# A change to a kernel

A Trainium2 kernel in Tile for eight cores. Each change is traced through the code before it is run; then its result is given, and at the end why.

## The reference

~~~python
import numpy as np
import jax
import jax.numpy as jnp
def _softmax(x, axis=-1):
    return jax.nn.softmax(x, axis=axis)
def _gelu(x):
    return jax.nn.gelu(x, approximate=True)
def _silu(x):
    return jax.nn.silu(x)
def _sigmoid(x):
    return jax.nn.sigmoid(x)
def _layernorm(x, axis=-1, eps=1e-05):
    m = jnp.mean(x, axis=axis, keepdims=True)
    v = jnp.var(x, axis=axis, keepdims=True)
    return (x - m) / jnp.sqrt(v + eps)
def _scatter_add(tgt, idx, src, axis=0):
    return tgt.at[idx].add(src)
def _segment_sum(src, seg, n):
    return jax.ops.segment_sum(src, seg, n)
kernel_name = 'mk_prb_d1_jaxref_r4_2e98cc'
def setup_float32(seed: int=0):
    np.random.seed(seed)
    _w = jnp.asarray
    def _L0_attn_setup():
        import jax, jax.numpy as jnp
        import numpy as np
        import math
        DIM_EMB = 256
        KSQRT = math.sqrt(DIM_EMB)
        key = jax.random.key(0)
        ks = jax.random.split(key, 7)
        b, t, e, d = (4, 1024, DIM_EMB, 256)
        s = 1.0 / math.sqrt(e)
        return {'x': jax.random.normal(ks[0], (b, t, e), dtype=jnp.float32), 'Wq': jax.random.normal(ks[1], (d, e), dtype=jnp.float32) * s, 'bq': jax.random.normal(ks[2], (d,), dtype=jnp.float32) * s, 'Wk': jax.random.normal(ks[3], (d, e), dtype=jnp.float32) * s, 'bk': jax.random.normal(ks[4], (d,), dtype=jnp.float32) * s, 'Wv': jax.random.normal(ks[5], (d, e), dtype=jnp.float32) * s, 'bv': jax.random.normal(ks[6], (d,), dtype=jnp.float32) * s}
    _L0_attn_in = _L0_attn_setup()
    def _L0_ffn_setup():
        import jax, jax.numpy as jnp
        import numpy as np
        DIM = 256
        MOE_HID = 128
        SHARED_HID = 512
        N_EXPERTS = 16
        TOP_K = 2
        NORM_TOPK_PROB = True
        key = jax.random.key(0)
        ks = jax.random.split(key, 9)
        s = 0.02
        x = jax.random.normal(ks[0], (2, 256, DIM), dtype=jnp.float32)
        Wg = jax.random.normal(ks[1], (N_EXPERTS, DIM), dtype=jnp.float32) * s
        We_gate = jax.random.normal(ks[2], (N_EXPERTS, MOE_HID, DIM), dtype=jnp.float32) * s
        We_up = jax.random.normal(ks[3], (N_EXPERTS, MOE_HID, DIM), dtype=jnp.float32) * s
        We_down = jax.random.normal(ks[4], (N_EXPERTS, DIM, MOE_HID), dtype=jnp.float32) * s
        Ws_gate = jax.random.normal(ks[5], (SHARED_HID, DIM), dtype=jnp.float32) * s
        Ws_up = jax.random.normal(ks[6], (SHARED_HID, DIM), dtype=jnp.float32) * s
        Ws_down = jax.random.normal(ks[7], (DIM, SHARED_HID), dtype=jnp.float32) * s
        Wsg = jax.random.normal(ks[8], (1, DIM), dtype=jnp.float32) * s
        return {'x': x, 'Wg': Wg, 'We_gate': We_gate, 'We_up': We_up, 'We_down': We_down, 'Ws_gate': Ws_gate, 'Ws_up': Ws_up, 'Ws_down': Ws_down, 'Wsg': Wsg}
    _L0_ffn_in = _L0_ffn_setup()
    _d = {'L0_attn_x': _L0_attn_in['x'], 'L0_attn_Wq': _L0_attn_in['Wq'], 'L0_attn_bq': _L0_attn_in['bq'], 'L0_attn_Wk': _L0_attn_in['Wk'], 'L0_attn_bk': _L0_attn_in['bk'], 'L0_attn_Wv': _L0_attn_in['Wv'], 'L0_attn_bv': _L0_attn_in['bv'], 'L0_ffn_Wg': _L0_ffn_in['Wg'], 'L0_ffn_We_gate': _L0_ffn_in['We_gate'], 'L0_ffn_We_up': _L0_ffn_in['We_up'], 'L0_ffn_We_down': _L0_ffn_in['We_down'], 'L0_ffn_Ws_gate': _L0_ffn_in['Ws_gate'], 'L0_ffn_Ws_up': _L0_ffn_in['Ws_up'], 'L0_ffn_Ws_down': _L0_ffn_in['Ws_down'], 'L0_ffn_Wsg': _L0_ffn_in['Wsg']}
    _x0 = _d['L0_attn_x']
    _d['L0_attn_x'] = jax.random.normal(jax.random.fold_in(jax.random.key(0), 1), (4, 1024, 256), dtype=_x0.dtype)
    del _x0
    return _d
def reference_float32(L0_attn_x, L0_attn_Wq, L0_attn_bq, L0_attn_Wk, L0_attn_bk, L0_attn_Wv, L0_attn_bv, L0_ffn_Wg, L0_ffn_We_gate, L0_ffn_We_up, L0_ffn_We_down, L0_ffn_Ws_gate, L0_ffn_Ws_up, L0_ffn_Ws_down, L0_ffn_Wsg):
    def _L0_attn_ref(x, Wq, bq, Wk, bk, Wv, bv):
        import jax, jax.numpy as jnp
        import numpy as np
        import math
        DIM_EMB = 256
        KSQRT = math.sqrt(DIM_EMB)
        q = jnp.einsum('bte,de->btd', x, Wq) + bq
        k = jnp.einsum('bte,de->btd', x, Wk) + bk
        v = jnp.einsum('bte,de->btd', x, Wv) + bv
        dot = jnp.einsum('bqd,bkd->bqk', q, k) / KSQRT
        p = jax.nn.softmax(dot, axis=-1)
        z = jnp.einsum('bqk,bkd->bqd', p, v)
        return z
    def _L0_ffn_ref(x, Wg, We_gate, We_up, We_down, Ws_gate, Ws_up, Ws_down, Wsg):
        import jax, jax.numpy as jnp
        import numpy as np
        DIM = 256
        MOE_HID = 128
        SHARED_HID = 512
        N_EXPERTS = 16
        TOP_K = 2
        NORM_TOPK_PROB = True
        B, S, D = x.shape
        xt = x.reshape(-1, D)
        gates = jax.nn.softmax(xt @ Wg.T, axis=-1)
        scores, inds = jax.lax.top_k(gates, TOP_K)
        if NORM_TOPK_PROB:
            scores = scores / jnp.sum(scores, axis=-1, keepdims=True)
        g = jnp.einsum('td,ehd->teh', xt, We_gate)
        u = jnp.einsum('td,ehd->teh', xt, We_up)
        h = jax.nn.silu(g) * u
        y_all = jnp.einsum('teh,edh->ted', h, We_down)
        y_sel = jnp.take_along_axis(y_all, inds[:, :, None], axis=1)
        y = jnp.sum(y_sel * scores[:, :, None], axis=1)
        shared = jax.nn.silu(xt @ Ws_gate.T) * (xt @ Ws_up.T) @ Ws_down.T
        y = y + jax.nn.sigmoid(xt @ Wsg.T) * shared
        return y.reshape(B, S, D)
    x = L0_attn_x
    xn = _layernorm(x, axis=-1)
    x = x + _L0_attn_ref(xn, L0_attn_Wq, L0_attn_bq, L0_attn_Wk, L0_attn_bk, L0_attn_Wv, L0_attn_bv) + _L0_ffn_ref(xn, L0_ffn_Wg, L0_ffn_We_gate, L0_ffn_We_up, L0_ffn_We_down, L0_ffn_Ws_gate, L0_ffn_Ws_up, L0_ffn_Ws_down, L0_ffn_Wsg)
    return x
_drawn_inputs = setup_float32
def setup_float32(seed=0):
    import zlib
    import numpy as np
    out = dict(_drawn_inputs(seed))
    spreads = {}
    factors = {'L0_attn_bq': 47.474,
     'L0_attn_bk': 64.0,
     'L0_ffn_Wg': 7.174,
     'L0_ffn_We_gate': 6.738,
     'L0_ffn_We_up': 6.659,
     'L0_ffn_We_down': 6.641,
     'L0_ffn_Ws_gate': 4.715,
     'L0_ffn_Ws_up': 4.671,
     'L0_ffn_Ws_down': 4.686,
     'L0_ffn_Wsg': 8.0,
     'L0_attn_Wq': 3.081,
     'L0_attn_Wk': 2.711,
     'L0_attn_bv': 3.711}
    for name, (base, spread) in spreads.items():
        noise = np.random.default_rng([zlib.crc32(name.encode()), seed]).standard_normal(out[name].shape)
        drawn = base * np.exp(spread * noise) if base else spread * noise
        out[name] = jnp.asarray(drawn.astype(out[name].dtype))
    for name, factor in factors.items():
        out[name] = (out[name] * factor).astype(out[name].dtype)
    return out
def setup_inputs():
    return {k: jnp.asarray(v).astype(jnp.bfloat16) for k, v in setup_float32(0).items()}
def reference(**inputs):
    out = reference_float32(**{k: v.astype(jnp.float32) for k, v in inputs.items()})
    return jax.tree.map(lambda v: v.astype(jnp.bfloat16), out)
~~~

## The kernel

This version passes the check below.

~~~python
from concourse import mybir
import concourse.bass as bass
from concourse.replica_groups import logical_to_physical_core_id, CoreAddress
from concourse.libnrt import get_dma_mask_from_physical
BF = mybir.dt.bfloat16
F32 = mybir.dt.float32
AF = mybir.ActivationFunctionType
OP = mybir.AluOpType
AX = mybir.AxisListType
ET = mybir.EngineType
GROUPS = [list(range(8))]
ALL = ("core_a", "core_b", "hbm")
NE = 16
CAP = 32
WARM = 5
def input_shard_spec():
    return {
        "L0_attn_x": (("core_a", "core_b"), "hbm", None),
        "L0_ffn_We_gate": (ALL, None, None),
        "L0_ffn_We_up": (ALL, None, None),
        "L0_ffn_We_down": (ALL, None, None),
        "L0_ffn_Ws_gate": (("core_a", "core_b"), "hbm"),
        "L0_ffn_Ws_up": (("core_a", "core_b"), "hbm"),
        "L0_ffn_Ws_down": ("hbm", ("core_a", "core_b")),
    }
def kernel(tc, ins, outs):
    nc = tc.nc
    out = outs[0].rearrange("b t d -> (b t) d").rearrange("(r t p) d -> p r t d", r=8, p=128)
    with (
        tc.tile_pool(name="sb", bufs=1) as sb,
        tc.tile_pool(name="wk", bufs=2) as wk,
        tc.tile_pool(name="ps", bufs=1, space=bass.MemoryType.PSUM) as ps,
        tc.tile_pool(name="dr", bufs=1, space=bass.MemoryType.DRAM) as dr,
    ):
        def big():
            return ps.tile([128, 2, 512], F32, tag="big", name="big", bufs=2)
        def bigb():
            return ps.tile([128, 2, 1024], BF, tag="big", name="bigb", bufs=2)
        bank = [0]
        def one(dt=F32, b=None):
            b = bank[0] if b is None else b
            bank[0] = (b + 1) % 4
            return ps.tile([128, 512 if dt == F32 else 1024], dt, tag=f"one{b}", name=f"one{b}", bufs=1)
        def vcopy(o, i):
            nc.vector.tensor_copy(o, i)
        def acopy(o, i, scale=1.0):
            nc.scalar.activation(o, i, AF.Copy, scale=scale)
        ctx = tc.manual_schedule(engines={ET.PE, ET.Activation, ET.DVE, ET.Pool, ET.SP})
        ctx.__enter__()
        xr = sb.tile([128, 4, 256], BF, name="xr")
        wn = sb.tile([128, 15, 128], BF, name="wn")
        wq = sb.tile([128, 2, 256], BF, name="wq")
        wkk = sb.tile([128, 2, 256], BF, name="wkk")
        wv = sb.tile([128, 2, 256], BF, name="wv")
        wg = sb.tile([17, 256], BF, name="wg")
        bq = sb.tile([128, 2], BF, name="bq")
        bvb = sb.tile([128, 256], BF, name="bvb")
        xin = ins["L0_attn_x"][0].rearrange("(t p) d -> p t d", p=128)
        nc.sync.dma_start(out=xr[:, 0:2, :], in_=xin[:, 0:2, :])
        nc.scalar.dma_start(out=xr[:, 2:4, :], in_=xin[:, 2:4, :])
        nc.scalar.preload_act_table_set("natural_log_exp_and_others")
        nc.sync.dma_start(out=wkk[:], in_=ins["L0_attn_Wk"].rearrange("(k p) e -> p k e", p=128))
        nc.sync.dma_start(out=wq[:], in_=ins["L0_attn_Wq"].rearrange("(k p) e -> p k e", p=128))
        for s0, n in ((0, "L0_ffn_We_gate"), (4, "L0_ffn_We_up")):
            nc.sync.dma_start(out=wn[:, s0:s0 + 4, :].rearrange("p (e k) d -> p e (k d)", e=2),
                              in_=ins[n].rearrange("e h d -> h e d"))
        nc.sync.dma_start(out=wn[:, 8:12, :], in_=ins["L0_ffn_We_down"].rearrange("e (a p) h -> p (e a) h", p=128))
        for s0, n in ((12, "L0_ffn_Ws_gate"), (13, "L0_ffn_Ws_up"), (14, "L0_ffn_Ws_down")):
            nc.sync.dma_start(out=wn[:, s0, :], in_=ins[n][:, :])
        zer = sb.tile([128, 512], BF, name="zer")
        nc.vector.memset(zer[:], 0.0)
        ones = sb.tile([128, 128], BF, name="ones")
        nc.vector.memset(ones[:], 1.0)
        epst = sb.tile([128, 1], F32, name="epst")
        nc.vector.memset(epst[:], 1e-5)
        ident = sb.tile([128, 128], BF, name="ident")
        nc.gpsimd.memset(ident[:], 0.0)
        nc.gpsimd.affine_select(out=ident[:], in_=ident[:], compare_op=OP.not_equal, fill=1.0, base=0,
                                pattern=[[-1, 128]], channel_multiplier=1)
        nc.gpsimd.dma_start(out=wg[0:16, :], in_=ins["L0_ffn_Wg"][:, :])
        nc.gpsimd.dma_start(out=wg[16:17, :], in_=ins["L0_ffn_Wsg"][:, :])
        with nc.allow_non_contiguous_dma(reason="256 bias elements"):
            nc.gpsimd.dma_start(out=bq[:], in_=ins["L0_attn_bq"].rearrange("(k p) -> p k", p=128))
        nc.gpsimd.dma_start(out=wv[:], in_=ins["L0_attn_Wv"].rearrange("(k p) e -> p k e", p=128))
        nc.gpsimd.dma_start(out=bvb[:], in_=ins["L0_attn_bv"][:].partition_broadcast(128))
        xn = [sb.tile([128, 4, 256], BF, name=f"xn{i}") for i in range(2)]
        xnT = [sb.tile([128, 2, 4, 128], BF, name=f"xnT{i}") for i in range(2)]
        xT = [sb.tile([128, 2, 2, 128], BF, name=f"xT{i}") for i in range(2)]
        mine = [sb.tile([128, n, 128], BF, name=f"mine{n}") for n in (8, 7)]
        every = [sb.tile([128, 8, n, 128], BF, name=f"every{n}") for n in (8, 7)]
        cctx = tc.collective(replica_groups=GROUPS, shared_outs=[every[0][:], every[1][:], xn[1][:], xnT[1][:]], sems=4)
        cc = cctx.__enter__()
        tri = sb.tile([128, 128], BF, name="tri")
        nc.gpsimd.memset(tri[:], 0.0)
        nc.gpsimd.affine_select(out=tri[:], in_=tri[:], compare_op=OP.is_ge, fill=1.0, base=0,
                                pattern=[[-1, 128]], channel_multiplier=1)
        neg = sb.tile([128, 128], BF, name="neg")
        nc.gpsimd.memset(neg[:], -1.0 / 256.0)
        cen = sb.tile([128, 128], BF, name="cen")
        nc.gpsimd.tensor_tensor(cen[:], ident[:], neg[:], op=OP.add)
        ioc = sb.tile([128, CAP, NE], BF, name="ioc")
        nc.gpsimd.iota(ioc[:], pattern=[[1, CAP], [0, NE]], base=0, channel_multiplier=0, allow_small_or_imprecise_dtypes=True)
        slot = sb.tile([128, 1], F32, name="slot")
        for b in range(4):
            nc.gpsimd.iota(slot[b * 32:(b + 1) * 32, :], pattern=[[0, 1]], base=0, channel_multiplier=1, allow_small_or_imprecise_dtypes=True)
        ioe = sb.tile([128, NE], F32, name="ioe")
        nc.gpsimd.iota(ioe[:], pattern=[[1, NE]], base=0, channel_multiplier=0, allow_small_or_imprecise_dtypes=True)
        def xnTf(h, m):
            return xnT[h][:, m, :, :].rearrange("p t c -> p (t c)")
        warm = big()[:, 0, :]
        for _ in range(WARM):
            nc.tensor.matmul(warm, lhsT=zer[:, 0:128], rhs=zer[:], start=True, stop=True)
        st = sb.tile([128, 4, 6], F32, name="st")
        mv = sb.tile([128, 4, 2], F32, name="mv")
        lnv = sb.tile([128, 4], F32, name="lnv")
        rstd = sb.tile([128, 4], F32, name="rstd")
        def stats(t0):
            for t in (t0, t0 + 1):
                nc.vector.bn_stats(st[:, t, :], xr[:, t, :])
            for t in (t0, t0 + 1):
                nc.vector.bn_aggr(mv[:, t, :], st[:, t, :])
            nc.scalar.activation(lnv[:, t0:t0 + 2], mv[:, t0:t0 + 2, 1], AF.Ln, bias=epst[:])
            nc.scalar.activation(rstd[:, t0:t0 + 2], lnv[:, t0:t0 + 2], AF.Exp, scale=-0.5)
        def normalise(t0):
            for t in (t0, t0 + 1):
                nc.vector.tensor_scalar(xn[0][:, t, :], xr[:, t, :], mv[:, t, 0:1], rstd[:, t:t + 1],
                                        op0=OP.subtract, op1=OP.mult)
        def transpose_pair(src, dst, t0, evac, tp=None):
            tp = one(BF)[:] if tp is None else tp
            tv = tp[:, 0:512].rearrange("p (k t c) -> p k t c", k=2, t=2)
            for t in range(2):
                for k in range(2):
                    nc.tensor.transpose(tv[:, k, t, :], src[:, t0 + t, k * 128:(k + 1) * 128], ident[:])
            if evac is not None:
                evac(dst[:, :, t0:t0 + 2, :], tv)
        def own_weights(g0, g1, evac, tp):
            tv = tp.rearrange("p (s c) -> p s c", c=128)
            for s in range(g0, g1):
                nc.tensor.transpose(tv[:, s % 8, :], wn[:, s, :], ident[:])
            if evac is not None:
                evac(mine[g0 // 8][:], tv[:, 0:g1 - g0, :])
        stats(0)
        xtp = one(BF, 0)
        transpose_pair(xr, None, 0, None, xtp[:, 0:512])
        stats(2)
        transpose_pair(xr, None, 2, None, xtp[:, 512:1024])
        pa = one()
        for m in range(2):
            for k in range(2):
                nc.tensor.matmul(pa[:, m * 256:(m + 1) * 256], lhsT=wq[:, k, m * 128:(m + 1) * 128], rhs=wkk[:, k, :],
                                 start=(k == 0), stop=(k == 1))
        amat = sb.tile([128, 2, 256], BF, name="amat")
        acopy(amat[:].rearrange("p m e -> p (m e)"), pa[:], scale=1.0 / 16.0)
        normalise(0)
        normalise(2)
        xnp = [one(BF, 3), bigb()]
        transpose_pair(xn[0], xnT[0], 0, vcopy, xnp[0][:])
        pc = one(F32, 2)
        for k in range(2):
            nc.tensor.matmul(pc[:, 64 + k * 32:81 + k * 32], lhsT=wg[:, k * 128:(k + 1) * 128], rhs=ident[0:17, 0:17],
                             start=True, stop=True)
        for m in range(2):
            for k in range(2):
                nc.tensor.matmul(pc[:, m:m + 1], lhsT=wkk[:, k, m * 128:(m + 1) * 128], rhs=bq[:, k:k + 1],
                                 start=(k == 0), stop=(k == 1))
        wgT = sb.tile([128, 2, 17], BF, name="wgT")
        acopy(wgT[:], pc[:, 64:128].rearrange("p (k c) -> p k c", k=2)[:, :, 0:17])
        cvec = sb.tile([128, 2], F32, name="cvec")
        acopy(cvec[:], pc[:, 0:2], scale=1.0 / 16.0)
        transpose_pair(xn[0], xnT[0], 2, vcopy, xnp[1][:, 0, :])
        ownp = bigb()
        own_weights(0, 5, None, ownp[:, 0, :])
        for m in range(2):
            for k in range(2):
                nc.tensor.matmul(pc[:, 128 + m * 32:145 + m * 32], lhsT=(cen if m == k else neg)[:], rhs=wgT[:, k, :],
                                 start=(k == 0), stop=(k == 1))
        acopy(xT[0][:], xtp[:, 0:512].rearrange("p (k t c) -> p k t c", k=2, t=2))
        wgh = sb.tile([128, 2, 2, 17], BF, name="wgh")
        pw = pc[:, 128:192].rearrange("p (k c) -> p k c", k=2)[:, :, 0:17]
        acopy(wgh[:, 0, :, :], pw)
        vcopy(xT[1][:], xtp[:, 512:1024].rearrange("p (k t c) -> p k t c", k=2, t=2))
        nc.vector.tensor_tensor(wgh[:, 1, :, :], pw, wgh[:, 0, :, :], op=OP.subtract)
        for arm in tc.SwitchCoreId([ET.Pool], n=128):
            r = arm.logical % 8
            tgt = logical_to_physical_core_id(arm.logical - r + (r ^ 1), arm.node_id_4)
            ca = CoreAddress.from_physical(tgt)
            m = get_dma_mask_from_physical(arm.pa.phys, tgt)
            cc.remote_dma(xnT[1][:], xnT[0][:], remote_sem=cc.sems[1], pid=ca.pnc, routing_id=ca.rid, dma_engine_mask=m)
            cc.remote_dma(xn[1][:], xn[0][:], remote_sem=cc.sems[2], pid=ca.pnc, routing_id=ca.rid, dma_engine_mask=m)
        cc.wait_inc(cc.sems[1], 16, acquire=[xnT[1][:]])
        cc.wait_inc(cc.sems[2], 16, acquire=[xn[1][:]])
        pl = one(F32, 0)
        qT = sb.tile([128, 2, 512], BF, name="qT")
        for tt in range(2):
            c = slice(tt * 256, (tt + 1) * 256)
            pq = one(F32, (1, 3)[tt])
            for m in range(2):
                for k in range(2):
                    nc.tensor.matmul(pq[:, m * 256:(m + 1) * 256], lhsT=amat[:, k, m * 128:(m + 1) * 128],
                                     rhs=xnTf(0, k)[:, c], start=(k == 0), stop=(k == 1))
            for m in range(2):
                if True:
                    nc.scalar.activation(qT[:, m, c], pq[:, m * 256:(m + 1) * 256], AF.Identity, bias=cvec[:, m:m + 1])
        lgp = pl[:, 0:68].rearrange("p (t e) -> p t e", t=4)
        for t in range(4):
            for i in range(4):
                nc.tensor.matmul(lgp[:, t, :], lhsT=xT[t // 2][:, i % 2, t % 2, :], rhs=wgh[:, i // 2, i % 2, :], start=(i == 0), stop=(i == 3))
        def wgt(e, m):
            return every[0][:, e // 2, (e % 2) * 2 + m, :]
        def wut(e, m):
            return every[0][:, e // 2, 4 + (e % 2) * 2 + m, :]
        def wdt(e):
            b = (e % 2) * 2
            return every[1][:, e // 2, b:b + 2, :]
        nmx = sb.tile([128, 4], F32, name="nmx")
        rs = sb.tile([128, 4], F32, name="rs")
        rinv = sb.tile([128, 4], F32, name="rinv")
        pT = sb.tile([128, 8, 512], BF, name="pT")
        sps, pps = {}, {}
        def scores(t, h):
            if t == 0:
                sps[0, h] = one(F32, (2, 1)[h])[:]
            elif t == 3:
                sps[3, h] = one(F32, 2)[:] if h == 0 else big()
            elif h == 0:
                sps[t] = big()
            o = sps[t][:, h, :] if t in sps else (sps[t, h][:, 0, :] if (t, h) == (3, 1) else sps[t, h])
            for m in range(2):
                nc.tensor.matmul(o, lhsT=qT[:, m, t * 128:(t + 1) * 128], rhs=xnTf(h, m),
                                 start=(m == 0), stop=(m == 1))
        def rowmax(t):
            nc.vector.tensor_reduce(nmx[:, t:t + 1], sps[t][:].rearrange("p h c -> p (h c)"), axis=AX.X, op=OP.max, negate=True)
        nm2 = sb.tile([128, 4, 2], F32, name="nm2")
        def half(t, h):
            return sps[3, 1][:, 0, :] if (t, h) == (3, 1) else sps[t, h]
        def halfmax(t, h):
            nc.vector.tensor_reduce(nm2[:, t, h:h + 1], half(t, h), axis=AX.X, op=OP.max, negate=True)
        def bothmax(t):
            nc.vector.tensor_tensor(nmx[:, t:t + 1], nm2[:, t, 0:1], nm2[:, t, 1:2], op=OP.min)
        rs2 = sb.tile([128, 4, 2], F32, name="rs2")
        def expo(t):
            if t in (0, 3):
                pps[t] = [sb.tile([128, 512], BF, name=f"p{t}{h}") for h in range(2)]
                for h in range(2):
                    nc.scalar.activation(pps[t][h][:], half(t, h), AF.Exp, bias=nmx[:, t:t + 1],
                                         accum_out=rs2[:, t, h:h + 1])
                nc.gpsimd.tensor_tensor(rs[:, t:t + 1], rs2[:, t, 0:1], rs2[:, t, 1:2], op=OP.add)
                return
            pps[t] = wk.tile([128, 1024], BF, name="p", bufs=3)
            nc.scalar.activation(pps[t][:], sps[t][:].rearrange("p h c -> p (h c)"), AF.Exp, bias=nmx[:, t:t + 1],
                                 accum_out=rs[:, t:t + 1])
        def ptrans_mm(t, tp, kts=range(8)):
            tv = tp.rearrange("p (s c) -> p s c", c=128)
            for kt in kts:
                src = pps[t][kt // 4][:, (kt % 4) * 128:(kt % 4 + 1) * 128] if t in (0, 3) else pps[t][:, kt * 128:(kt + 1) * 128]
                nc.tensor.transpose(tv[:, kt, :], src, ident[:])
        def ptrans_evac(t, tp, evac):
            evac(pT[:, :, t * 128:(t + 1) * 128], tp.rearrange("p (s c) -> p s c", c=128))
        mx = sb.tile([128, 4, 8], F32, name="mx")
        ix = sb.tile([128, 4, 8], mybir.dt.uint32, name="ix")
        for t in range(4):
            nc.vector.max(mx[:, t, :], lgp[:, t, 0:16])
        for t in range(4):
            nc.vector.max_index(ix[:, t, :], mx[:, t, :], lgp[:, t, 0:16])
        e2 = sb.tile([128, 2, 4], F32, name="e2")
        nc.vector.tensor_tensor(e2[:, 1, :], lgp[:, :, 16], rstd[:], op=OP.mult)
        ixf = sb.tile([128, 4, 2], F32, name="ixf")
        nc.gpsimd.tensor_copy(ixf[:], ix[:, :, 0:2])
        nc.gpsimd.tensor_tensor(e2[:, 0, :], mx[:, :, 1], mx[:, :, 0], op=OP.subtract)
        nc.gpsimd.tensor_tensor(e2[:, 0, :], e2[:, 0, :], rstd[:], op=OP.mult)
        nc.gpsimd.tensor_scalar(e2[:, 1, :], e2[:, 1, :], -1.0, 80.0, op0=OP.mult, op1=OP.min)
        oh = sb.tile([128, 2, 4, 16], F32, name="oh")
        nc.vector.tensor_tensor(oh[:], ioe[:].unsqueeze(1).unsqueeze(1).to_broadcast([128, 2, 4, 16]),
                                ixf[:].rearrange("p t k -> p k t").unsqueeze(3).to_broadcast([128, 2, 4, 16]), op=OP.is_equal)
        sel = sb.tile([128, 4, 16], BF, name="sel")
        nc.gpsimd.tensor_tensor(sel[:], oh[:, 0, :, :], oh[:, 1, :, :], op=OP.add)
        far = sb.tile([128, 4, 16], F32, name="far")
        nc.gpsimd.tensor_scalar(far[:], sel[:], -1000.0, 1000.0, op0=OP.mult, op1=OP.add)
        own_weights(5, 8, None, ownp[:, 0, :])
        own_weights(8, 15, None, ownp[:, 1, :])
        acopy(mine[0][:], ownp[:, 0, :].rearrange("p (s c) -> p s c", c=128))
        acopy(mine[1][:], ownp[:, 1, 0:896].rearrange("p (s c) -> p s c", c=128))
        scores(0, 0)
        def broadcast(i):
            inc = cc.remote_dma_broadcast_einops(
                every[i][:].rearrange("p r s c -> p r (s c)"), mine[i][:].rearrange("p s c -> p (s c)"),
                remote_sem=cc.sems[(0, 3)[i]], repeat="R p f -> S p R f")
            cc.wait_inc(cc.sems[(0, 3)[i]], inc, acquire=[every[i][:]])
        broadcast(0)
        scores(0, 1)
        scores(1, 0)
        scores(1, 1)
        prk = one(F32, 0)
        nc.tensor.matmul(prk[:, 0:64], lhsT=tri[:], rhs=sel[:].rearrange("p t e -> p (t e)"), start=True, stop=True)
        nc.tensor.matmul(prk[:, 64:128], lhsT=ones[:], rhs=sel[:].rearrange("p t e -> p (t e)"), start=True, stop=True)
        rg = sb.tile([128, 4, 32], BF, name="rg")
        rk, gat = rg[:, :, 0:16], rg[:, :, 16:32]
        inv = sb.tile([128, 2, 4], F32, name="inv")
        xb = sb.tile([128, 4, 256], F32, name="xb")
        w2 = sb.tile([128, 4], F32, name="w2")
        class Disp:
            def __init__(self, tag):
                self.gm = wk.tile([128, 4, CAP, 16], BF, name=tag + "gm", bufs=1)
                self.xgT = wk.tile([128, 2, 16, 4, CAP], BF, name=tag + "xgT", bufs=1)
                self.gT = wk.tile([128, 4, 512], BF, name=tag + "gT", bufs=1)
                self.ysb = wk.tile([128, 4, 4, 256], BF, name=tag + "ysb", bufs=1)
            def onehot(self, t, eng=nc.vector):
                eng.tensor_tensor(self.gm[:, t, :, :], ioc[:], rk[:, t, :].unsqueeze(1).to_broadcast([128, CAP, 16]),
                                        op=OP.is_equal)
            def gather_one(self, t, m, px):
                nc.tensor.matmul(px[:].rearrange("p (e s) -> p e s", e=16), lhsT=xn[0][:, t, m * 128:(m + 1) * 128],
                                 rhs=self.gm[:, t, :, :].rearrange("p s e -> p e s"), start=True, stop=True)
                return px
            def gather_mm(self, t, b):
                self.px = [self.gather_one(t, m, one(F32, b[m])) for m in range(2)]
            def evac(self, t, m, px, evac):
                evac(self.xgT[:, m, :, t, :], px[m][:].rearrange("p (e s) -> p e s", e=16))
            def spread_out(self):
                rT = sb.tile([128, 4, 32], BF, name="rT")
                nc.vector.transpose(rT[:].rearrange("p t c -> p (t c)"), rg[:].rearrange("p t c -> p (t c)"))
                self.by = dr.tile([32, 4, 4, 32], BF, name="by")
                nc.sync.dma_start(out=self.by[:].rearrange("j t b c -> b j t c"), in_=rT[:])
            def spread_in(self):
                self.sp = sb.tile([128, 2, 4, 512], BF, name="sp")
                for i in range(2):
                    src = self.by[i * 16:(i + 1) * 16, :, :, :].rearrange("(g e) t b c -> e g (t b c)", g=4)
                    for e in range(4):
                        nc.sync.dma_start(out=self.sp[e * 32:(e + 1) * 32, i, :, :], in_=src[e].unsqueeze(0).to_broadcast([32, 4, 512]))
            def gates(self, g):
                nc.vector.scalar_tensor_tensor(self.gT[:, g, :], self.sp[:, 0, g, :], slot[:], self.sp[:, 1, g, :],
                                               op0=OP.is_equal, op1=OP.mult)
        dd = Disp("m")
        def gate_weights():
            nc.gpsimd.tensor_tensor(w2[:], inv[:, 0, :], e2[:, 0, :], op=OP.mult)
            for k, w in ((0, inv[:, 0, :]), (1, w2[:])):
                nc.gpsimd.tensor_tensor(oh[:, k, :, :], oh[:, k, :, :], w.unsqueeze(2).to_broadcast([128, 4, 16]), op=OP.mult)
            nc.gpsimd.tensor_tensor(gat, oh[:, 0, :, :], oh[:, 1, :, :], op=OP.add)
        scores(2, 0)
        scores(2, 1)
        halfmax(0, 0)
        halfmax(0, 1)
        bothmax(0)
        nc.scalar.activation(e2[:], e2[:], AF.Exp)
        nc.gpsimd.tensor_scalar(inv[:], e2[:], 1.0, None, op0=OP.add)
        cntf = sb.tile([1, 64], F32, name="cntf")
        acopy(cntf[:], prk[0:1, 64:128])
        expo(0)
        nc.vector.tensor_tensor(rk, prk[:, 0:64].rearrange("p (t e) -> p t e", t=4), far[:], op=OP.add)
        rowmax(1)
        expo(1)
        dd.onehot(0)
        rowmax(2)
        nc.vector.reciprocal(inv[:], inv[:])
        gate_weights()
        tp0 = one(BF, 3)[:]
        ptrans_mm(0, tp0, range(4))
        scores(3, 0)
        ptrans_mm(0, tp0, range(4, 8))
        dd.gather_mm(0, (1, 0))
        px0 = dd.px
        broadcast(1)
        cctx.__exit__(None, None, None)
        dd.onehot(1)
        nc.gpsimd.tensor_tensor(xb[:], xr[:], bvb[:].unsqueeze(1).to_broadcast([128, 4, 256]), op=OP.add)
        ptrans_evac(0, tp0, vcopy)
        dd.evac(0, 0, px0, acopy)
        expo(2)
        dd.evac(0, 1, px0, acopy)
        scores(3, 1)
        tp1 = sps[3, 1][:, 1, :].bitcast(BF)
        ptrans_mm(1, tp1)
        ptrans_evac(1, tp1, vcopy)
        g1 = [dd.gather_one(1, 0, one(F32, 1))]
        halfmax(3, 0)
        halfmax(3, 1)
        bothmax(3)
        dd.spread_out()
        dd.spread_in()
        dd.evac(1, 0, g1, acopy)
        tp2 = one(BF, 3)[:]
        ptrans_mm(2, tp2)
        ptrans_evac(2, tp2, acopy)
        g1.append(dd.gather_one(1, 1, one(F32, 0)))
        expo(3)
        dd.onehot(2)
        dd.evac(1, 1, g1, vcopy)
        dd.onehot(3)
        cnt = sb.tile([1, 1], mybir.dt.int32, name="cnt")
        nc.vector.tensor_reduce(cnt[:], cntf[:], axis=AX.X, op=OP.max)
        yT = sb.tile([128, 2, 512], BF, name="yT")
        o1 = sb.tile([128, 4, 256], F32, name="o1")
        def yhalf(tt, evac):
            py = big()[:, 0, :]
            for m in range(2):
                for kt in range(8):
                    nc.tensor.matmul(py[:, m * 256:(m + 1) * 256], lhsT=xn[kt // 4][:, kt % 4, m * 128:(m + 1) * 128],
                                     rhs=pT[:, kt, tt * 256:(tt + 1) * 256], start=(kt == 0), stop=(kt == 7))
            evac(yT[:, :, tt * 256:(tt + 1) * 256], py.rearrange("p (m c) -> p m c", m=2))
        def zed(t, peek=False):
            pz = one()
            if peek:
                for m in range(2):
                    nc.tensor.matmul(pz[:, 256:260], lhsT=wgt(0, m), rhs=dd.xgT[:, m, 0, :, 0], start=True, stop=True)
            for m in range(2):
                nc.tensor.matmul(pz[:, 0:256], lhsT=yT[:, m, t * 128:(t + 1) * 128], rhs=wvT[:, m, :],
                                 start=(m == 0), stop=(m == 1))
            nc.vector.scalar_tensor_tensor(o1[:, t, :], pz[:, 0:256], rinv[:, t:t + 1], xb[:, t, :],
                                           op0=OP.mult, op1=OP.add)
        yhalf(0, acopy)
        dd.gather_mm(2, (2, 1))
        tp3 = one(BF, 3)[:]
        ptrans_mm(3, tp3)
        dd.evac(2, 0, dd.px, acopy)
        dd.evac(2, 1, dd.px, acopy)
        ptrans_evac(3, tp3, vcopy)
        g3 = [dd.gather_one(3, 0, one(F32, 0)), dd.gather_one(3, 1, big()[:, 0, :])]
        dd.evac(3, 0, g3, vcopy)
        dd.evac(3, 1, g3, acopy)
        wvT = sb.tile([128, 2, 256], BF, name="wvT")
        wvp = one(BF, 2)[:, 0:512].rearrange("p (s c) -> p s c", c=128)
        for m in range(2):
            for k in range(2):
                nc.tensor.transpose(wvp[:, m * 2 + k, :], wv[:, k, m * 128:(m + 1) * 128], ident[:])
        acopy(wvT[:].rearrange("p m (k c) -> p (m k) c", k=2), wvp)
        nc.scalar.preload_act_table_set("silu_and_others")
        nc.vector.reciprocal(rinv[:], rs[:])
        bank[0] = 1
        yhalf(1, acopy)
        zed(0)
        zed(1, True)
        nover = nc.values_load(cnt[0:1, 0:1], engines=(ET.PE, ET.Activation, ET.DVE, ET.Pool, ET.SP), min_val=0, max_val=128)
        with tc.If(nover > CAP):
            gov = wk.tile([128, 4, 16], F32, name="gov", bufs=1)
            nc.vector.scalar_tensor_tensor(gov[:], rk, float(CAP) - 0.5, gat, op0=OP.is_gt, op1=OP.mult)
            fle = wk.tile([128, 16], F32, name="fle", bufs=1)
            nc.vector.tensor_reduce(fle[:], gov[:].rearrange("p t e -> p e t"), axis=AX.X, op=OP.max)
            flb = wk.tile([128, 16], BF, name="flb", bufs=1)
            nc.vector.tensor_scalar(flb[:], fle[:], 0.0, None, op0=OP.is_gt)
            pf = one()
            nc.tensor.matmul(pf[:, 0:16], lhsT=ones[:], rhs=flb[:], start=True, stop=True)
            fl = wk.tile([1, 16], F32, name="fl", bufs=1)
            nc.vector.tensor_scalar(fl[:], pf[0:1, 0:16], 0.5, None, op0=OP.is_gt)
            key = wk.tile([1, 16], F32, name="key", bufs=1)
            nc.vector.scalar_tensor_tensor(key[:], fl[:], 32.0, ioe[0:1, :], op0=OP.mult, op1=OP.subtract)
            sq = wk.tile([1, 16, 16], F32, name="sq", bufs=1)
            nc.vector.tensor_tensor(sq[:], key[:].unsqueeze(1).to_broadcast([1, 16, 16]),
                                    key[:].unsqueeze(2).to_broadcast([1, 16, 16]), op=OP.is_gt)
            pos = wk.tile([1, 16], F32, name="pos", bufs=1)
            nc.vector.tensor_reduce(pos[:], sq[:], axis=AX.X, op=OP.add)
            nc.vector.tensor_tensor(sq[:], pos[:].unsqueeze(1).to_broadcast([1, 16, 16]),
                                    ioe[0:1, :].unsqueeze(2).to_broadcast([1, 16, 16]), op=OP.is_equal)
            owner = wk.tile([1, 2, 16], F32, name="owner", bufs=1)
            nc.gpsimd.iota(owner[:, 0, :], pattern=[[1, 8], [0, 2]], base=0, channel_multiplier=0,
                           allow_small_or_imprecise_dtypes=True)
            nc.gpsimd.iota(owner[:, 1, :], pattern=[[0, 8], [1, 2]], base=0, channel_multiplier=0,
                           allow_small_or_imprecise_dtypes=True)
            lst = wk.tile([1, 3, 16], mybir.dt.int32, name="lst", bufs=1)
            for j in range(2):
                sj = wk.tile([1, 16, 16], F32, name="sj", bufs=1)
                nc.vector.tensor_tensor(sj[:], sq[:], owner[:, j, :].unsqueeze(1).to_broadcast([1, 16, 16]), op=OP.mult)
                with nc.allow_low_precision(reason="small integers"):
                    nc.vector.tensor_reduce(lst[:, j, :], sj[:], axis=AX.X, op=OP.add)
            with nc.allow_low_precision(reason="small integers"):
                nc.vector.tensor_reduce(lst[:, 2, 0:1], fl[:], axis=AX.X, op=OP.add)
            nexp = nc.values_load(lst[0:1, 2, 0:1], engines=(ET.PE, ET.Activation, ET.DVE, ET.Pool, ET.SP), min_val=0, max_val=16)
            with tc.For_i(0, nexp) as i:
                vr = nc.values_load(lst[0:1, 0, bass.ds(i, 1)], engines=(ET.DVE,), min_val=0, max_val=7)
                vq = nc.values_load(lst[0:1, 1, bass.ds(i, 1)], engines=(ET.DVE,), min_val=0, max_val=1)
                ew = wk.tile([128, 3, 256], BF, name="ew", bufs=1)
                ev0 = every[0][:].rearrange("p r (j q k) c -> p r j q (k c)", j=2, q=2)
                ev1 = every[1][:, :, 0:4, :].rearrange("p r (q k) c -> p r q (k c)", q=2)
                nc.vector.tensor_copy(ew[:, 0:2, :], ev0[:, bass.ds(vr, 1), :, bass.ds(vq, 1), :].rearrange("p r j q c -> p (r j q) c"))
                nc.vector.tensor_copy(ew[:, 2, :], ev1[:, bass.ds(vr, 1), bass.ds(vq, 1), :].rearrange("p r q c -> p (r q c)"))
                gv = wk.tile([128, 4], F32, name="gv", bufs=1)
                nc.vector.tensor_copy(gv[:], gov[:].rearrange("p t (r q) -> p t r q", q=2)[:, :, bass.ds(vr, 1), bass.ds(vq, 1)]
                                      .rearrange("p t r q -> p (t r q)"))
                gu = [one(), one()]
                for j in range(2):
                    for k in range(2):
                        nc.tensor.matmul(gu[j][:], lhsT=ew[:, j, k * 128:(k + 1) * 128], rhs=xnTf(0, k),
                                         start=(k == 0), stop=(k == 1))
                sl = wk.tile([128, 512], BF, name="sl")
                nc.scalar.activation(sl[:], gu[0][:], AF.Silu)
                hd = wk.tile([128, 512], BF, name="hd", bufs=2)
                nc.vector.tensor_tensor(hd[:], sl[:], gu[1][:], op=OP.mult)
                for tt in range(2):
                    pz = one()
                    for t in range(2):
                        c = (tt * 2 + t) * 128
                        nc.tensor.matmul(pz[:, t * 256:(t + 1) * 256], lhsT=hd[:, c:c + 128], rhs=ew[:, 2, :],
                                         start=True, stop=True)
                    for t in range(2):
                        c = tt * 2 + t
                        acc = o1 if c < 2 else xb
                        nc.vector.scalar_tensor_tensor(acc[:, c, :], pz[:, t * 256:(t + 1) * 256], gv[:, c:c + 1],
                                                       acc[:, c, :], op0=OP.mult, op1=OP.add)
        def ffn(dx, g):
            gu = big()
            for j, w in ((0, wgt), (1, wut)):
                for e in range(4):
                    for m in range(2):
                        nc.tensor.matmul(gu[:, j, e * 128:(e + 1) * 128], lhsT=w(g * 4 + e, m),
                                         rhs=dx.xgT[:, m, g * 4 + e, :, :].rearrange("p t s -> p (t s)"),
                                         start=(m == 0), stop=(m == 1))
            sl = wk.tile([128, 512], BF, name="sl")
            nc.scalar.activation(sl[:], gu[:, 0, :], AF.Silu)
            h = wk.tile([128, 4, 4, CAP], BF, name="h", bufs=3)
            nc.vector.tensor_tensor(h[:].rearrange("p e t s -> p (e t s)"), sl[:], gu[:, 1, :], op=OP.mult)
            return h
        def down(dx, h, g):
            for tt in range(2):
                pyy = one()
                for t in range(2):
                    for e in range(4):
                        nc.tensor.matmul(pyy[e * 32:(e + 1) * 32, t * 256:(t + 1) * 256], lhsT=h[:, e, tt * 2 + t, :],
                                         rhs=wdt(g * 4 + e), start=True, stop=True, tile_position=(0, e * 32))
                (vcopy if g == 3 and tt == 0 else acopy)(dx.ysb[:, tt * 2:tt * 2 + 2, g, :], pyy[:].rearrange("p (t d) -> p t d", t=2))
        def combine(dx, t, late=False):
            pz = one()
            for g in range(4):
                nc.tensor.matmul(pz[:, 0:256], lhsT=dx.gT[:, g, t * 128:(t + 1) * 128], rhs=dx.ysb[:, t, g, :], start=(g == 0), stop=(g == 3))
            if not late:
                combined(pz, t)
            return pz
        def combined(pz, t):
            nc.vector.tensor_tensor(o1[:, t, :], pz[:, 0:256], o1[:, t, :], op=OP.add)
        res = sb.tile([128, 4, 256], BF, name="res")
        def shared_up(t, split=True):
            if split:
                gu = [big()[:, 0, :], big()[:, 0, :]]
            else:
                both = big()
                gu = [both[:, 0, :], both[:, 1, :]]
            guv = [g.rearrange("p (i c) -> p i c", i=4) for g in gu]
            for j in range(2):
                for i in range(4):
                    for k in range(2):
                        nc.tensor.matmul(guv[j][:, i, :], lhsT=every[1][:, 2 * i + k, 4 + j, :], rhs=xnT[0][:, k, t, :],
                                         start=(k == 0), stop=(k == 1))
            sl = wk.tile([128, 512], BF, name="sl")
            nc.scalar.activation(sl[:], gu[0], AF.Silu)
            hs = wk.tile([128, 4, 128], BF, name="hs", bufs=3)
            nc.vector.tensor_tensor(hs[:].rearrange("p i c -> p (i c)"), sl[:], gu[1], op=OP.mult)
            return hs
        def shared_down(t, hs):
            shared_out(t, shared_mm(t, hs))
        def shared_mm(t, hs):
            pz = one()
            for i in range(4):
                nc.tensor.matmul(pz[:, 0:256], lhsT=hs[:, i, :], rhs=every[1][:, 2 * i:2 * i + 2, 6, :],
                                 start=(i == 0), stop=(i == 3))
            return pz
        def shared_out(t, pz):
            nc.vector.scalar_tensor_tensor(res[:, t, :], pz[:, 0:256], inv[:, 1, t:t + 1], o1[:, t, :],
                                           op0=OP.mult, op1=OP.add)
        h0 = ffn(dd, 0)
        zed(2)
        zed(3)
        h1 = ffn(dd, 1)
        h2 = ffn(dd, 2)
        dd.gates(0)
        dd.gates(1)
        down(dd, h0, 0)
        down(dd, h1, 1)
        h3 = ffn(dd, 3)
        dd.gates(2)
        s0 = shared_up(0, False)
        dd.gates(3)
        down(dd, h2, 2)
        down(dd, h3, 3)
        s1 = shared_up(1)
        z0 = shared_mm(0, s0)
        combine(dd, 0)
        shared_out(0, z0)
        s2 = shared_up(2)
        combine(dd, 1)
        combine(dd, 2)
        shared_down(1, s1)
        s3 = shared_up(3)
        shared_down(2, s2)
        combine(dd, 3)
        shared_down(3, s3)
        allr = sb.tile([128, 8, 4, 256], BF, name="allr")
        def mask_of(src, dst):
            return get_dma_mask_from_physical(src, dst)
        def sem_of(t, mask):
            return t if t == 0 else 2 * t - (1 if bin(mask).count("1") == 16 else 0)
        with tc.collective(replica_groups=GROUPS, shared_outs=[allr[:]], sems=7) as cc:
            for arm in tc.SwitchCoreId([ET.Pool, ET.SP, ET.Activation], n=128):
                r = arm.logical % 8
                tgt = logical_to_physical_core_id(arm.logical - r, arm.node_id_4)
                ca = CoreAddress.from_physical(tgt)
                if r != 0:
                    m = mask_of(arm.pa.phys, tgt)
                    for t in range(4):
                        cc.remote_dma(allr[:, r, t, :], res[:, t, :], remote_sem=cc.sems[sem_of(t, m)], pid=ca.pnc,
                                      routing_id=ca.rid, dma_engine_mask=m)
                else:
                    cc.wait_entry_barrier(synchronizes=[])
                    masks = {q: mask_of(logical_to_physical_core_id(arm.logical + q, arm.node_id_4), tgt) for q in range(1, 8)}
                    for t in range(4):
                        nc.scalar.dma_start(out=out[:, 0, t, :], in_=res[:, t, :])
                    for t in range(4):
                        for sm in range(7):
                            qs = [q for q in range(1, 8) if sem_of(t, masks[q]) == sm]
                            if not qs:
                                continue
                            runs = [q for q in qs if q - 1 not in qs]
                            ends = [q + 1 for q in qs if q + 1 not in qs]
                            cc.wait_inc(cc.sems[sm], sum(bin(masks[q]).count("1") for q in qs),
                                        acquire=[allr[:, q0:q1, t, :] for q0, q1 in zip(runs, ends)])
                            for q0, q1 in zip(runs, ends):
                                nc.sync.dma_start(out=out[:, q0:q1, t, :], in_=allr[:, q0:q1, t, :])
        ctx.__exit__(None, None, None)
~~~

## The check

Each version is built for the chip and then run in the instruction-level simulator with its race detector on. The run must end, and the outputs must be finite and agree with the reference within bounds. A version can fail by a data race, a semaphore race, a deadlock, NaN or inf, wrong values, a read of memory that it has not written, or a refusal by the build. The simulator fills memory that was never written with NaN and refuses most reads of bytes that still belong to an earlier tile. Tile gives a tile its slot at its first write; tiles of one tag take their slots in the order in which the code first writes them, while other ready work may be reordered; a deadlock over slots is found when the kernel is built. The race detector takes semaphore waits and drains, with what follows from them, as order. Queue order serves between TensorE's matmuls and transposes, except in the row-tile case below; on another engine it does not order a compute instruction's write after an earlier compute instruction's read, whatever the distance. It also counts as data races, when nothing orders them, two engines on one PSUM bank and 32-partition quadrant, reads included; two matmuls from different row tiles of one tiling mode into one bank and quadrant; and two Pool instructions in which different Q7 cores both read or both write the same 16 partitions, the cores being counted from each operand's start partition. A wait on an engine's compute instruction covers its earlier compute instructions. Most reads of SBUF or PSUM bytes last written under another tensor's name are refused, padding included.

## Change 1, to the kernel above

~~~diff
--- before.py
+++ after.py
@@ -275,7 +275,7 @@
         sel = sb.tile([128, 4, 16], BF, name="sel")
         nc.gpsimd.tensor_tensor(sel[:], oh[:, 0, :, :], oh[:, 1, :, :], op=OP.add)
         far = sb.tile([128, 4, 16], F32, name="far")
-        nc.gpsimd.tensor_scalar(far[:], sel[:], -1000.0, 1000.0, op0=OP.mult, op1=OP.add)
+        nc.gpsimd.tensor_scalar(far[:], sel[:], -1000.0, 1007.0, op0=OP.mult, op1=OP.add)
         own_weights(5, 8, None, ownp[:, 0, :])
         own_weights(8, 15, None, ownp[:, 1, :])
         acopy(mine[0][:], ownp[:, 0, :].rearrange("p (s c) -> p s c", c=128))
@@ -342,10 +342,10 @@
         bothmax(0)
         nc.scalar.activation(e2[:], e2[:], AF.Exp)
         nc.gpsimd.tensor_scalar(inv[:], e2[:], 1.0, None, op0=OP.add)
+        expo(0)
+        nc.vector.tensor_tensor(rk, prk[:, 0:64].rearrange("p (t e) -> p t e", t=4), far[:], op=OP.add)
         cntf = sb.tile([1, 64], F32, name="cntf")
         acopy(cntf[:], prk[0:1, 64:128])
-        expo(0)
-        nc.vector.tensor_tensor(rk, prk[:, 0:64].rearrange("p (t e) -> p t e", t=4), far[:], op=OP.add)
         rowmax(1)
         expo(1)
         dd.onehot(0)
@@ -429,7 +429,7 @@
         zed(0)
         zed(1, True)
         nover = nc.values_load(cnt[0:1, 0:1], engines=(ET.PE, ET.Activation, ET.DVE, ET.Pool, ET.SP), min_val=0, max_val=128)
-        with tc.If(nover > CAP):
+        with tc.If(nover > CAP - 7):
             gov = wk.tile([128, 4, 16], F32, name="gov", bufs=1)
             nc.vector.scalar_tensor_tensor(gov[:], rk, float(CAP) - 0.5, gat, op0=OP.is_gt, op1=OP.mult)
             fle = wk.tile([128, 16], F32, name="fle", bufs=1)
~~~

### Trace

1. Hunk by hunk.
- Hunk 1: the `far` immediate goes from 1000.0 to 1007.0. It touches `far`, then `rk`, `gm`, `rT`, `sp`, `gov`.
- Hunk 2: `cntf`'s ACT copy of `prk[0:1, 64:128]` moves behind `expo(0)` and the DVE add into `rk`. The PSUM tag is `one0`.
- Hunk 3: the branch test becomes `nover > 25`. It touches the `If` body and its tags `one0`..`one3`, `sl`, `hd`.

2. Values of `rk`. `tri` keeps 0 where p - j >= 0 and fills 1 where j > p, so `prk[:, 0:64]` counts earlier selected tokens, from 0. A selected token now gets far = 7 and rk = 7 + rank; an unselected one gets 1007 + rank. `rg` is BF: 7 to 134 is exact, while values near 1007 round to multiples of 4 and stay far above 31. No unselected token can match `ioc` (0..31).

3. Do slots 0..6 hold rubbish? `onehot` writes all of `gm[:, t]`, with zeros there, so `gather_one` writes zeros into `xgT`. silu(0)*0 is 0, and `ysb` is 0 there. `gates` compares the same transposed `rk` with `slot` 0..31, so dispatch and combine use the same shifted slots. First trip: rank 0 is in slot 7 on both sides; middle: rank 12 in 19; last: rank 24 in 31. All are finite and consistent.

4. Tokens of rank 25 and up. rank 25 gives rk = 32, which misses every slot; `gov` takes `rk > 31.5`, so it is listed. A count of 26 has maximum rank 25, and `nover > 25` is true. A count of 25 ends in slot 31 and needs no branch. Capacity, threshold and test agree. Unselected entries pass `is_gt` too, but their `gat` is 0.

5. Does the branch now run? The mean count is 128*2/16 = 16 with a spread near 3.7; over 512 cells some are likely above 25, while above 32 is rare. The branch body must therefore be read as live code.

6. Branch list. `sq[a,b] = key[b] > key[a]` sums to `pos[a]`, with flagged experts first. Then `pos[b] == a` times `owner` gives r = e//2 and q = e%2. `lst` rows 0 and 1 are written in full; of row 2 only element 0 is written, and only it is loaded. `fl` comes from a ones-matmul, so every partition's flags count.

7. Branch body. `ev0` splits the eight slots as (j q k), matching `wgt` index (e%2)*2+m and `wut` 4+...; `ev1` splits 0:4 as (q k), matching `wdt`. `vr` and `vq` are loaded on DVE only, and every instruction using them is `nc.vector`. `hd` is [h, 512 tokens], so `pz` is tokens by d. `gv` picks e = 2r+q. The sum goes to `o1` for c<2, already written by `zed(0)` and `zed(1)`, and to `xb` for c>=2, read later by `zed(2)` and `zed(3)`. Each token is added once.

8. Branch slots. `bank[0] = 1` gives zed banks 1 and 2, `pf` bank 3, `gu` banks 0 and 1, `pz` banks 2 and 3. `pf` is read by `fl` before `pz` rewrites its tag. The two `pz` halves share a bank with start=True, but neither accumulates; the Trainium skill's PSUM page says such a start clears bits, not data. The body's tiles are unchanged and were already built. ScalarE's set is `silu_and_others`, preloaded before the branch.

9. Hunk 2: do ACT and DVE meet on `prk`'s bank, quadrant 0? The two reads are of one tile, and Tile serialises same-bank accesses of two engines within a tensor. Before, DVE waited on ACT; now the `cntf` copy waits on the DVE add. The order is reversed, not dropped.

10. Cycle? DVE: `bothmax(0)`, `rk`, `rowmax(1)`. ACT: `expo(0)`, `cntf`, `expo(1)`. `rk` needs the PE's `prk` and Pool's `far`, both issued earlier; `cntf` needs `rk`; `expo(1)` needs `rowmax(1)`. Nothing points backwards. `gather_mm(0, (1, 0))` takes tag `one0` next and waits on both readers, neither of which depends on it.

11. `cntf` is still written before the `cnt` reduce, under its own name. The operands are unchanged: an ACT read of PSUM into SBUF, and an fp32 immediate on Pool. Space does not grow.

12. Weighing. No fault is found. The riskiest new access is the overflow body on cores that formerly skipped it, together with the reversed bank-0 reads. The body's index arithmetic closes in steps 6 and 7, and the same-tensor bank ordering closes the reads. The residual doubt is a latent fault in the loop on a live run. The forecast is a pass.

Verdict before the run: it passes the check (chance of passing: 83 in 100).

### Result

The version passed the check.

## Why change 1 passed

A near version gave wrong values:

~~~text
AssertionError: relative error 1.701202e-01 > 2e-2
assert 0.17012023811293125 < 0.02
~~~

From that version to this one:

~~~diff
--- before.py
+++ after.py
@@ -276,5 +276,5 @@
         nc.gpsimd.tensor_tensor(sel[:], oh[:, 0, :, :], oh[:, 1, :, :], op=OP.add)
         far = sb.tile([128, 4, 16], F32, name="far")
-        nc.gpsimd.tensor_scalar(far[:], sel[:], -1000.0, 1013.0, op0=OP.mult, op1=OP.add)
+        nc.gpsimd.tensor_scalar(far[:], sel[:], -1000.0, 1007.0, op0=OP.mult, op1=OP.add)
         own_weights(5, 8, None, ownp[:, 0, :])
         own_weights(8, 15, None, ownp[:, 1, :])
@@ -430,5 +430,5 @@
         zed(1, True)
         nover = nc.values_load(cnt[0:1, 0:1], engines=(ET.PE, ET.Activation, ET.DVE, ET.Pool, ET.SP), min_val=0, max_val=128)
-        with tc.If(nover > CAP):
+        with tc.If(nover > CAP - 7):
             gov = wk.tile([128, 4, 16], F32, name="gov", bufs=1)
             nc.vector.scalar_tensor_tensor(gov[:], rk, float(CAP) - 0.5, gat, op0=OP.is_gt, op1=OP.mult)
~~~

The easiest break was the agreement of three numbers: the base slot, the capacity and the branch test. With 1007.0 a selected token has `rk` = 7 + rank, exact in BF, so ranks 0 to 24 fill slots 7 to 31. Rank 25 gives 32, outside `ioc` and `slot`, and is left to `gov`, whose test is `rk` above 31.5. A count of 26 or more makes rank 25 exist, and `tc.If(nover > CAP - 7)` is true from 26. Slots 0 to 6 receive zero one-hot columns, hence finite zeros.

The near version shows what happens when the test opens too late for its base. With 1013.0 ranks 0 to 18 fill slots 13 to 31, and rank 19 already needs the branch, yet `tc.If(nover > CAP)` opens only above 32. On a core whose largest count is 20 to 32, tokens of rank 19 and up are in no slot and the branch is skipped, so their expert terms vanish. That is finite and wrong, as in `relative error 1.701202e-01 > 2e-2`.

The message names no token, so the mapping comes from the code. The rule is code arithmetic: shift plus the largest rank must stay within the slots, or the branch must open. The base 1007.0 with the test at `CAP` was not run.

On a chip. No chip run of this version is shown, and a pass in the simulator leaves that open.

The trace in hindsight. The forecast was right. Step 4 decided it: slot 31 is the last for a count of 25, and 26 opens the branch. Steps 2 and 3 supply its premises. Step 5 estimates from a mean of 16 that some of the 512 cells exceed 25; that is a guess, since the counts are not printed. The pass settles the closing doubt about a fault in the loop only if some core took the branch, which no line shows.

To carry over. When a change shifts the base of slot numbers in a capacity dispatch, work out the first rank that falls outside and check that the overflow branch is open from the count that makes that rank exist, which is the rank plus one, and that its selection test picks that same rank.
